# A change to a kernel

A Trainium2 kernel in raw Bass. Each change is traced through the code before it is run; then its result is given, and at the end why.

## The inputs

From the reference program:

~~~python
kernel_name = 'mk_gnn_preln_d2_gnn_r8_6cdd21'
~~~

The reference program's inputs, by name, type and shape:

~~~text
x: float32 [6250, 128]
src: int32 [206250]
dst: int32 [206250]
L0_gnn_W1: float32 [128, 128]
L0_gnn_b1: float32 [128]
L0_gnn_W2: float32 [128, 128]
L0_gnn_b2: float32 [128]
L0_gnn_ln1_g: float32 [128]
L0_gnn_ln1_b: float32 [128]
L0_gnn_ln2_g: float32 [128]
L0_gnn_ln2_b: float32 [128]
L0_gnn_ei_w1: float32 [256, 64]
L0_gnn_ei_b1: float32 [64]
L0_gnn_ei_w2: float32 [64, 64]
L0_gnn_ei_b2: float32 [64]
L0_gnn_eu_w1: float32 [320, 128]
L0_gnn_eu_b1: float32 [128]
L0_gnn_eu_w2: float32 [128, 64]
L0_gnn_eu_b2: float32 [64]
L0_gnn_lne_g: float32 [64]
L0_gnn_lne_b: float32 [64]
L0_gnn_ew_w: float32 [64, 1]
L0_gnn_ew_b: float32 [1]
L1_gnn_W: float32 [256, 128]
L1_gnn_b: float32 [128]
~~~

## The kernel

This version passes the check below. Parts that the changes do not touch are left out, as marked.

~~~python
import concourse.bass as bass
from concourse import mybir
from contextlib import ExitStack
F32 = mybir.dt.float32
I32 = mybir.dt.int32
BF16 = mybir.dt.bfloat16
F16 = mybir.dt.float16
ALU = mybir.AluOpType
ACT = mybir.ActivationFunctionType
AXX = mybir.AxisListType.X
ds = bass.ds
SP = mybir.EngineType.SP
DVE = mybir.EngineType.DVE
POOL = mybir.EngineType.Pool
def build(nc, x, src, dst, W1, b1, W2, b2, ln1_g, ln1_b, ln2_g, ln2_b, ei_w1, ei_b1, ei_w2, ei_b2,
          eu_w1, eu_b1, eu_w2, eu_b2, lne_g, lne_b, ew_w, ew_b, L1_W, L1_b, out):
    P = 128
    N, D = x.shape
    E = src.shape[0]
    NT = -(-N // P)
    NPAD = NT * P
# ... lines 22 to 24 left out
    GE = SUB * P
    U = 4
    G = -(-E // (GE * U)) * U
    STEPS = G // U
    EPAD = G * GE
    GP = STEPS
    WIN = 32
    MAXR = N // WIN + 1
    NALL = NPAD + WIN
# ... lines 34 to 37 left out
    CW = 11
    CGE = 2 * P
    CG = 26
    CB = -(-E // (CGE * CG))
    CMAXR = N // CW + 1
    CT = 25
    CELLS = NT * CW
    CN = CG * CW
    QG = G * GE // CGE
# ... lines 47 to 51 left out
    K = G * SUB
    CREDIT = 4
    LN_EPS = 1e-5
    def done(i):
        return i + 1 + CREDIT
    ctx = ExitStack()
    with ctx:
        sb = lambda n, s, d=F32: ctx.enter_context(nc.sbuf_tensor(n, s, d))
        sem = lambda n: ctx.enter_context(nc.semaphore(n))
        dram = lambda n, s, d=F32: nc.dram_tensor(n, s, d, kind="Internal").ap()
        rel_d = dram("rel_d", (EPAD,))
        span_d = dram("span_d", (G,), I32)
        base_d = dram("base_d", (G,), I32)
        deg_d = dram("deg_d", (2, NPAD))
        srcp_d = dram("srcp_d", (EPAD,), BF16)
        kept_d = dram("kept_d", (G, P, SUB * D))
# ... lines 68 to 73 stand in the diff
        tab_pr = dram("tab_pr", (NPAD, PR + D))
        tab_qs = dram("tab_qs", (NALL, PR))
        counts_sb = sb("counts", [P, NT * CN])
        x_sb = counts_sb[:, 0:NT * D].rearrange("p (t d) -> p t d", d=D)
# ... lines 78 to 83 stand in the diff
        assert 2 * U * SUB * (ED + D) <= NT * D and 2 * U * SUB * (PR + D) <= 2 * NT * D and WE <= P
        rows_kept = area[:, 0:2 * U * SUB * D].rearrange("p (s u e) -> p s u e", s=2, u=U)
# ... lines 86 to 101 left out
        pieces = sb("pieces", [P, 3 * NT * D // 2 + 2 * 2 * (P + CELLS + 1) // 2])
        h3 = pieces[:, 0:3 * NT * D // 2].bitcast(BF16).rearrange("p (k t d) -> p k t d", k=3, d=D)
# ... lines 104 to 125 left out
        srct = sb("srct", [P, K])
        iota_t = sb("iota_t", [P, HT])
        neg_p = sb("neg_p", [P, 1])
        s_off = sb("s_off", [P, 1])
# ... lines 130 to 135 stand in the diff
        tmpb = sb("tmpb", [P, K])
        idx = sb("idx", [P, 2, U * SUB], I32)
        o_idx = 3 * NT * D // 2 - K
        idx_all = pieces[:, o_idx:o_idx + K].bitcast(I32)
# ... lines 140 to 158 left out
        base_sb = sb("base_sb", [1, QG], I32)
        cell_ids = sb("cell_ids", [P, CELLS + 1], F16)
        part_ids = sb("part_ids", [P, P], BF16)
        staged_sums = sb("staged_sums", [P, 2, CN])
# ... lines 163 to 203 left out
        pb = lambda n: ctx.enter_context(nc.psum_tensor(n, [P, 512], F32))
        pt = [pb("pt0"), pb("pt1")]
        pu = [pb("pu0"), pb("pu1")]
        pz = [pb("pz0"), pb("pz1")]
        pd = [pb("pd0"), pb("pd1")]
        s_load = sem("loaded")
        s_store = sem("stored")
        s_pool = sem("pool_step")
        s_dve = sem("dve_step")
# ... lines 213 to 217 left out
        s_hotT = sem("hotT_ready")
        s_hot = sem("hot_ready")
        s_t = sem("t_done")
        s_relu = sem("t_relu_done")
        s_u = sem("u_done")
        s_urelu = sem("u_relu_done")
        s_z = sem("z_done")
        s_zcp = sem("z_copied")
        s_sum = sem("sum_done")
        s_acc = sem("acc_added")
        s_stage = sem("tile_staged")
        s_keep = [[sem(f"rows_kept{s}_{u}") for u in range(U)] for s in range(2)]
        s_sq = sem("distance_squared")
# ... lines 231 to 234 left out
        s_sig = sem("weights_made")
        s_sqrt = sem("root_done")
        s_kept = sem("weights_kept")
        s_hit = sem("one_hots_ready")
        s_built = sem("counts_built")
        s_count = sem("counts_copied")
        s_prod = sem("counts_times_rows")
        s_staged = sem("sums_staged")
# ... lines 243 to 263 left out
        s_cols = sem("index_columns_copied")
# ... lines 265 to 271 left out
        s_cast2 = sem("second_piece_made")
# ... lines 273 to 279 stand in the diff
        s_scaled2 = sem("x_scales")
        s_norm2 = sem("x_normalized")
        all_sems = [s_load, s_store, s_pool, s_dve, s_act, s_pe, s_idx, *sum(s_gat, []), *sum(s_win, []), s_hotT, s_hot, s_t,
                    s_relu, s_u, s_urelu, s_z, s_zcp, s_sum, s_acc, s_stage, s_sig, s_sqrt, s_kept,
                    *sum(s_keep, []), s_sq, s_oh, s_look, s_pick, s_w, s_hit, s_built, s_count, s_prod, s_staged, s_fold, s_pads, s_dsts, s_srcs, *s_x,
# ... lines 285 to 291 stand in the diff
            nc.gpsimd.sem_clear(range(all_sems[0].num, all_sems[0].num + len(all_sems)))
            nc.all_engine_barrier()
        def chain(eng, sm):
            n = [0]
            def link(ins):
                n[0] += 1
                ins.then_inc(sm, 1)
                eng.wait_ge(sm, n[0])
            return link
        GROW = U * GE
        FILL = 4
        SLOTS = U * SUB
        NF = SLOTS // FILL
# ... lines 305 to 317 left out
        ROUND = 1.5 * 2.0 ** 23
        gdst_i = acc[0:GP, 0:GROW].bitcast(I32)
        grel_q = acc[0:GP, 0:GROW]
        gdst = acc[0:GP, GROW:2 * GROW]
# ... lines 322 to 335 left out
        cell_cols = rawz
# ... lines 337 to 358 left out
        with nc.Block() as block:
# ... lines 360 to 380 left out
            def _(sp):
# ... lines 382 to 395 left out
                sp.dma_start(tab_q[NPAD:NALL, :], zeros[:, 0:ED]).then_inc(s_store, 16)
                sp.dma_start(tab_qs[NPAD:NALL, :], zeros[:, 0:PR]).then_inc(s_store, 16)
                sp.wait_ge(s_rel, 6 + U)
                sp.dma_start(base_d.rearrange("(p u) -> p u", p=GP), gint[:, 0:U]).then_inc(s_store, 16)
                sp.dma_start(span_d.rearrange("(p u) -> p u", p=GP), gint[:, U:2 * U]).then_inc(s_span, 16)
                sp.dma_start(rel_d.rearrange("(p e) -> p e", p=GP), gdst).then_inc(s_store, 16)
                sp.wait_ge(s_relq, 6 + QS)
                sp.dma_start(cbase_d.rearrange("(p q) -> p q", p=GP), cint[:, 0:QS]).then_inc(s_store, 16)
                sp.dma_start(cspan_d.rearrange("(p q) -> p q", p=GP), cint[:, QS:2 * QS]).then_inc(s_span, 16)
                sp.wait_ge(s_span, 32)
                sp.dma_start(span_row, span_d.rearrange("(o g) -> o g", o=1)).then_inc(s_load, 16)
                sp.dma_start(base_sb[:, :], cspan_d.rearrange("(o g) -> o g", o=1)).then_inc(s_load, 16)
                rows_of = lambda d_: d_.rearrange("(p t) f -> p t f", t=NT)
                for k, (a, b) in enumerate(PIECES):
                    sp.wait_ge(s_norm, LAST_OF[k])
                    sp.dma_start(rows_of(tab_p)[:, a:b, ED:ED + D], h_sb[:, a:b, :]).then_inc(s_store, 16)
                    sp.wait_ge(s_tab, LAST_OF[k])
                    sp.dma_start(rows_of(tab_p)[:, a:b, 0:ED], big[:, a:b, 0:ED]).then_inc(s_store, 16)
                    sp.dma_start(rows_of(tab_q[0:NPAD, :])[:, a:b, :], big[:, a:b, ED:2 * ED]).then_inc(s_store, 16)
                sp.wait_ge(s_srcq, 7)
                sp.dma_start(srcp_d.rearrange("(p e) -> p e", p=GP), gsrcp).then_inc(s_store, 16)
                sp.wait_ge(s_cols, 4 * NF)
                sp.dma_start(cell_d, cell_cols[:, :]).then_inc(s_store, 16)
                sp.wait_ge(s_store, 16 * (4 + 1 + 12 + 2))
            @block.scalar
            def _(act):
                def load(d_, s_):
                    act.dma_start(d_, s_).then_inc(s_weights, 16)
                load(w_pq[:, 0:ED], ei_w1[0:D, :])
# ... lines 425 to 529 left out
            def _(dve):
# ... lines 531 to 647 left out
                nc.vector.tensor_copy(wz[:, :], pd[1][:, 160:160 + ED + 1])
# ... lines 649 to 654 stand in the diff
                link(nc.vector.tensor_scalar(rounds_sb[:, 1:2], rounds_sb[:, 0:1], 5, None, ALU.arith_shift_right))
# ... lines 656 to 662 left out
                link(nc.vector.tensor_copy(rounds_sb[:, 3:4], top))
# ... lines 664 to 670 stand in the diff
                    sp.dma_start(base_sb[:, 0:G], base_d.rearrange("(o g) -> o g", o=1)).then_inc(s_load, 16)
                    sp.wait_ge(s_load, 16)
                @block.vector
                def _(dve):
                    nc.vector.tensor_copy(iota_row[:, :], iota_row0[:, :])
                    nc.vector.tensor_copy(iota_col[:, :], iota_col0[:, :])
# ... lines 677 to 684 stand in the diff
            link(nc.vector.tensor_scalar(iota_col[:, :], iota_col[:, :], float(WIN), None, ALU.add))
            link(nc.vector.tensor_scalar(base_sb[:, 0:G], base_sb[:, 0:G], WIN, NPAD, ALU.add, ALU.min))
# ... lines 687 to 711 left out
        def bases_of(eng, it):
            return nc.values_load_multi_w_load_instructions(
                base_sb[0:1, ds(it * U, U)], engines=(eng,), min_val=0, max_val=NALL - WIN)[1]
# ... lines 715 to 720 stand in the diff
            with nc.Block() as block:
                @block.sync
                def _(sp):
                    def windows_of(it, par, k, u, firsts):
                        i = it * U + u
                        sp.dma_start(rel_row[:, par, u, :],
                                     rel_d[ds(i * GE, GE)].rearrange("(o e) -> o e", o=1)
                                     .broadcast_to([WIN, GE])).then_inc(s_win[par][u], 16)
                        sp.dma_start(win[ED:WE, par, u, 0:width], wtab[ds(firsts[u], WIN), :]
                                     ).then_inc(s_win[par][u], 16)
                    def first_windows(it, par):
# ... lines 732 to 746 stand in the diff
                    with sp.Fori(0, (STEPS - 3) // 2) as q:
# ... lines 748 to 750 left out
                    for u in range(U):
                        keep_rows(sp, rows, STEPS - 2, 1, STEPS // 2 - 1, u, width)
# ... lines 753 to 759 stand in the diff
                @block.gpsimd
                def _(pool):
                    gather_rows(pool, rows, gtab, width + D, used)
                @block.vector
                def _(dve):
# ... lines 765 to 794 left out
                    def link(it, k, ins):
                        ins.then_inc(s_dve, 1)
                        dve.wait_ge(s_dve, it * LINKS + k)
# ... lines 798 to 814 left out
                    def hot_of(it):
                        dve.wait_ge(s_sum, done(it * U - 1))
                        nc.vector.tensor_tensor(
# ... lines 818 to 830 stand in the diff
                                                ALU.add).then_inc(s_acc, 1)
                    def step(it, par, k, behind, last):
                        if behind > 1:
                            keep_weights(it - 2)
                            firsts = bases_of(DVE, it - 2)
                        for u in range(U):
                            if update and not (last and u >= U - 2):
                                if u + 2 < U:
                                    hotT_of(it, par, k, u + 2)
# ... lines 840 to 845 stand in the diff
                                hot_of(it - 1)
                            if behind > 0 and update and u == 1:
# ... lines 848 to 854 stand in the diff
# ... lines 855 to 866 left out
                    for it in (STEPS - 2, STEPS - 1):
                        keep_weights(it)
                        firsts = bases_of(DVE, it)
# ... lines 870 to 874 left out
                def _(pe):
# ... lines 876 to 923 left out
                    def q_of(it, par, k, u):
                        i = it * U + u
                        pe.wait_ge(s_hotT, done(i))
                        pe.wait_ge(s_zcp, done(i - 2))
                        pe.wait_ge(s_gat[par][u], 16 * SUB * (k + 1))
                        pe.nop(nofuse=True)
                        for j in range(SUB):
# ... lines 931 to 940 stand in the diff
# ... lines 941 to 947 left out
# ... lines 948 to 954 stand in the diff
                        u_of(0, 0, 0)
                    step(0, 0, 0, True, False)
                    with pe.Fori(0, (STEPS - 3) // 2) as q:
                        step(2 * q + 1, 1, q, False, False)
# ... lines 959 to 969 stand in the diff
                        apart = uT[ED:WE, u % 2, :]
                        act.wait_ge(s_win[par][u], 32 * (k + 1))
                        act.wait_ge(s_hotT, done(i - 2))
                        nc.scalar.activation(apart, rel_row[:, par, u, :], ACT.Square, bias=iota_col[ED:WE, 0:1],
                                             scale=-1.0).then_inc(s_sq, 1)
# ... lines 975 to 991 left out
                    def relus(it, u):
# ... lines 993 to 998 left out
                        nc.scalar.activation(uT[:, u % 2, :], pu[u % 2][:, :], ACT.Relu,
                                             bias=eub1[:, 0:1]).then_inc(s_urelu, 1)
                    def next_indices(it, par, k):
                        for u in range(U):
                            act.wait_ge(s_gat[par][u], 16 * SUB * k)
# ... lines 1004 to 1013 stand in the diff
# ... lines 1014 to 1028 left out
                    with act.Fori(0, (STEPS - 3) // 2) as q:
                        step(2 * q + 1, 1, q, False)
# ... lines 1031 to 1036 stand in the diff
            end_stage()
            with nc.Block() as block:
                @block.vector
                def _(dve):
                    link = chain(dve, s_dve)
                    link(nc.vector.tensor_scalar(tmpb[:, :], rel[:, :], iota_row[:, 0:1], None, ALU.is_ge))
                    link(nc.vector.scalar_tensor_tensor(tmpb[:, :], rel[:, :], iota_row[:, WIN - 1:WIN], tmpb[:, :],
                                                        ALU.is_le, ALU.mult))
                    link(nc.vector.tensor_tensor(tmpb[:, :], tmpb[:, :], rawz[:, :], ALU.mult))
                    link(nc.vector.tensor_tensor(ew[:, :], ew[:, :], tmpb[:, :], ALU.add))
                    next_windows(dve, link)
            end_stage()
        def sum_kept_round(x_again=False):
# ... lines 1050 to 1065 left out
            with nc.Block() as block:
# ... lines 1067 to 1212 left out
                def _(pool):
# ... lines 1214 to 1216 left out
                    def step(it, par, k, before, left):
                        pool.wait_ge(s_staged, done(it))
                        firsts = bases_of(POOL, it)
# ... lines 1220 to 1227 left out
            with nc.Block() as block:
                @block.vector
                def _(dve):
# ... lines 1231 to 1237 stand in the diff
            with nc.Block() as block:
# ... lines 1239 to 1261 left out
                    def build(i, g):
                        pe.wait_ge(s_hit, done(i))
                        pe.wait_ge(s_count, done(i - 2))
                        for k, (t0, t1) in enumerate(halves):
                            for j in range(2):
                                last = nc.tensor.matmul(built[g % 2][k][:, 0:(t1 - t0) * CW], hit_p[:, g % 2, j, :],
                                                        hit_c[:, g % 2, j, t0 * CW:t1 * CW],
                                                        start=(j == 0), stop=(j == 1))
                        last.then_inc(s_built, 1)
# ... lines 1271 to 1280 left out
                    def batch(b, par, before):
                        for g in range(CG):
                            build(b * CG + g, g)
                            if before:
                                product(b - 1, 1 - par, g * NT // CG, (g + 1) * NT // CG)
# ... lines 1286 to 1293 left out
                def _(act):
# ... lines 1295 to 1304 left out
                    def stage_sums(b, par):
                        act.wait_ge(s_prod, done(b))
                        act.wait_ge(s_acc, done((b - 2) * CG + CG - 1 + CG))
                        nc.scalar.activation(staged_sums[:, par, :], pz[par][:, 0:CN], ACT.Copy).then_inc(s_staged, 1)
                    def batch(b, par, before):
                        act.wait_ge(s_prod, done(b - 2))
                        for g in range(CG):
                            take(b * CG + g, g, par)
                        if before:
                            stage_sums(b - 1, 1 - par)
# ... lines 1315 to 1319 left out
                    batch(CB - 1, 0, True)
# ... lines 1321 to 1349 stand in the diff
        def bc_rows(k, n):
# ... lines 1351 to 1427 left out
        def finish_first():
# ... lines 1429 to 1431 left out
            with nc.Block() as block:
                @block.gpsimd
                def _(pool):
                    for c in range(NC):
                        fetch_acc(pool, c, staged_)
# ... lines 1437 to 1535 left out
                def _(sp):
                    rows_of = lambda d_: d_.rearrange("(p t) f -> p t f", t=NT)
                    for k, (a, b) in enumerate(PIECES):
                        sp.wait_ge(s_aff, 2 * LAST_OF[k])
                        sp.dma_start(rows_of(tab_pr)[:, a:b, PR:PR + D], h_sb[:, a:b, :]).then_inc(s_store, 16)
                        sp.wait_ge(s_tab, LAST_OF[k])
                        sp.wait_ge(s_tab2, min(LAST_OF[k], NC - 1))
                        sp.dma_start(rows_of(tab_pr)[:, a:b, ED:PR], both[:, a:b, 0:D]).then_inc(s_store, 16)
                        sp.dma_start(rows_of(tab_qs[0:NPAD, :])[:, a:b, ED:PR], both[:, a:b, D:2 * D]).then_inc(s_store, 16)
                    sp.wait_ge(s_store, 16 * 3 * len(PIECES))
# ... lines 1546 to 1552 stand in the diff
                    def shift_x(c):
                        a, n = CHUNKS[c]
                        nc.gpsimd.tensor_tensor(x_sb[:, a:a + n, :], x_sb[:, a:a + n, :], bc_rows(5, n), ALU.add).then_inc(s_xb, 1)
                    def rest_of(c):
                        a, n = CHUNKS[c]
                        pool.wait_ge(s_cast, c + 1)
                        if c >= 2:
# ... lines 1560 to 1578 stand in the diff
                        rest_of(c)
# ... lines 1580 to 1600 left out
                def _(dve):
                    def affine(c):
# ... lines 1603 to 1609 left out
                        lane_statistics(dve, c, s_aff, 2, x_sb, lanes, s_stats2)
# ... lines 1611 to 1617 stand in the diff
                        a, n = CHUNKS[c]
                        dve.wait_ge(s_proj, c + 1)
# ... lines 1620 to 1627 stand in the diff
                        if c >= 1:
# ... lines 1629 to 1660 left out
                def _(act):
# ... lines 1662 to 1672 left out
                    def rows_of_last(c):
# ... lines 1674 to 1678 left out
                        last.then_inc(s_norm2, 1)
                        act.wait_ge(s_norm2, c + 1)
                        nc.scalar.activation(h3[:, 0, a:a + n, :], h_sb[:, a:a + n, :], ACT.Copy).then_inc(s_cast, 1)
# ... lines 1682 to 1688 stand in the diff
                        gelu(act, c)
# ... lines 1690 to 1707 left out
                    for c in range(HALF, NC + 1):
                        if c < NC:
                            rows_of_last(c)
                        if c > HALF:
                            copy_turned(act, c - 1, turned_)
# ... lines 1713 to 1725 stand in the diff
            norms, scales_ = s1, s2
            with nc.Block() as block:
                @block.gpsimd
                def _(pool):
                    for c in range(NC):
                        fetch_acc(pool, c, staged_)
                @block.tensor
                def _(pe):
                    for c in range(NC):
                        multiply_acc(pe, c, staged_, l1b[:, :])
# ... lines 1736 to 1800 left out
                def _(sp):
                    for k, (a, b) in enumerate(PIECES):
                        sp.dma_start(x_sb[:, a:b, :], x_d.rearrange("(p t) d -> p t d", t=NT)[:, a:b, :]).then_inc(s_x[k], 16)
                    for k, (a, b) in enumerate(PIECES):
                        sp.wait_ge(s_tab, LAST_OF[k])
                        x_parts(sp, out, a, b, s_store, False)
                    sp.wait_ge(s_store, sum(X_PARTS))
        def transpose_project(source, weight=None, width=D, into=None, add=False, to_acc=False):
# ... lines 1809 to 1815 left out
            with nc.Block() as block:
# ... lines 1817 to 1828 left out
                    def product(b, par, n):
                        if not to_acc:
                            pe.wait_ge(s_dve, done(b))
                            pe.wait_ge(s_act, done(b - 2))
                            for k in range(n):
                                last = nc.tensor.matmul(pu[par][:, k * P:k * P + width],
                                                        turned[:, par, k * P:(k + 1) * P], weight,
                                                        start=True, stop=True)
                            last.then_inc(s_u, 1)
# ... lines 1838 to 1868 left out
                def _(act):
# ... lines 1870 to 1894 left out
# ... lines 1895 to 1905 stand in the diff
                    for h in range(2):
                        sp.dma_start(dinv_h[h * HP:(h + 1) * HP, :],
                                     deg_d[0, :].rearrange("(p t) -> p t", t=HT)).then_inc(s_load, 16)
                    sp.wait_ge(s_load, 64)
# ... lines 1910 to 1925 left out
                def _(act):
                    act.wait_ge(s_load, 64)
# ... lines 1928 to 1950 stand in the diff
# ... lines 1951 to 1968 left out
~~~

## The check

Each version is built for the chip and then run in the instruction-level simulator with its race detector on. The run must end, and the outputs must be finite and agree with the reference within bounds. A version can fail by a data race, a semaphore race, a deadlock, NaN or inf, wrong values, a read of memory that it has not written, or a refusal by the build. The simulator fills memory that was never written with NaN and refuses most reads of bytes that still belong to an earlier tile.

## Change 1, to the kernel above

~~~diff
--- before.py
+++ after.py
@@ -68,6 +68,9 @@
         cbase_d = dram("cbase_d", (QG,), I32)
         cspan_d = dram("cspan_d", (QG,), I32)
         cell_d = dram("cell_d", (P, K))
+        pos_d = dram("pos_d", (P, K))
+        part_d = dram("part_d", (P, K))
+        counts_d = dram("counts_d", (QG, P, CELLS), BF16)
         x_d = dram("x_d", (NPAD, D))
         tab_p = dram("tab_p", (NPAD, ED + D))
         tab_q = dram("tab_q", (NALL, ED))
@@ -78,6 +81,9 @@
         h_sb = sb("h_sb", [P, NT, D])
         area = counts_sb[:, NT * D:2 * NT * D]
         counts = counts_sb[:, :].bitcast(BF16).rearrange("p (b t n) -> p b t n", b=2, t=NT)
+        counts_in = counts_sb[:, :].bitcast(BF16).rearrange("p (b g c) -> p b g c", b=2, g=CG)
+        HG = 2 * GE // CGE
+        staged_counts = area[:, 0:2 * U // 2 * HG * CELLS // 2].bitcast(BF16).rearrange("p (s g c) -> p s g c", s=U, g=HG)
         big = area[:, :].rearrange("p (t d) -> p t d", d=D)
         rows_first = counts_sb[:, 0:2 * U * SUB * (ED + D)].rearrange("p (s u j f) -> p s u j f", s=2, u=U, j=SUB)
         rows_again = counts_sb[:, 0:2 * U * SUB * (PR + D)].rearrange("p (s u j f) -> p s u j f", s=2, u=U, j=SUB)
@@ -130,6 +136,16 @@
         wd = sb("wd", [P, U * SUB])
         wr = sb("wr", [P, U * SUB])
         acc = sb("acc", [P, NALL])
+        deg_first = pieces[0:2, 0:NALL]
+        deg_again = acc[0:2, 0:NALL]
+        cell_codes = acc[:, 0:K]
+        src_parts = acc[:, K:2 * K]
+        src_cells = acc[:, 2 * K:3 * K]
+        o3 = 3 * K
+        hit_p0 = acc[:, o3:o3 + 2 * P].bitcast(BF16).rearrange("p (s j n) -> p s j n", s=2, j=2)
+        o3 += 2 * P
+        hit_c0 = acc[:, o3:o3 + 2 * (CELLS + 1)].bitcast(BF16).rearrange("p (s j n) -> p s j n", s=2, j=2)
+        assert o3 + 2 * (CELLS + 1) <= NPAD
         rel = sb("rel", [P, K])
         ew = sb("ew", [P, K])
         rawz = sb("rawz", [P, K])
@@ -273,7 +289,8 @@
         s_rest = sem("rest_made")
         s_split = sem("third_piece_made")
         s_code = sem("codes_made")
-        s_upper = sem("upper_half_marked")
+        s_cstore = [sem(f"counts_stored{s}") for s in range(U)]
+        s_cin = [sem(f"counts_in{s}") for s in range(2)]
         s_stats2 = sem("x_statistics")
         s_var2 = sem("x_variance")
         s_sqrt2 = sem("x_roots")
@@ -285,7 +302,7 @@
                     s_weights, s_consts, s_bias, s_rel, s_relq, s_srcq, s_span, s_stats, s_var, s_scaled, s_norm, s_turn,
                     s_turned, s_proj, s_tab, s_col, s_cols,
                     s_aggr, s_aggs, s_gelu, s_aff, s_tab2, s_xb, s_cast, s_cast2, s_rest,
-                    s_split, s_code, s_upper, s_stats2, s_var2, s_sqrt2, s_scaled2, s_norm2]
+                    s_split, s_code, *s_cstore, *s_cin, s_stats2, s_var2, s_sqrt2, s_scaled2, s_norm2]
         assert sorted(s.num for s in all_sems) == list(range(all_sems[0].num, all_sems[0].num + len(all_sems)))
         def end_stage():
             nc.gpsimd.dma_reset()
@@ -649,6 +666,18 @@
                 nc.vector.tensor_copy(wv[:, ED:ED + 1], pd[1][:, 136:137])
                 nc.vector.tensor_scalar(hsgw[:, :], pd[1][:, 140:141], 0.5, None, ALU.mult)
                 nc.vector.tensor_tensor(eub1[:, :], eub1[:, :], pd[1][:, 144:145], ALU.add)
+                code_link = chain(dve, s_code)
+                dve.wait_ge(s_cols, 4 * NF)
+                upper = tmpb
+                nc.vector.tensor_tensor(src_parts, idx_all, srct[:, :], ALU.subtract)
+                nc.vector.tensor_scalar(src_cells, srct[:, :], float(CW), 1.0, ALU.mult, ALU.add)
+                code_link(nc.vector.tensor_scalar(upper[:, :], srct[:, :], float(NT), None, ALU.is_ge))
+                nc.vector.tensor_scalar(src_parts, src_parts, 1.0 / NT, ROUND, ALU.mult, ALU.add)
+                code_link(nc.vector.scalar_tensor_tensor(src_cells, upper[:, :], -float(NT * CW), src_cells, ALU.mult, ALU.add))
+                nc.vector.scalar_tensor_tensor(src_parts, src_parts, ROUND, upper[:, :], ALU.subtract, ALU.add)
+                code_link(nc.vector.tensor_tensor(cell_codes, src_cells, cell_cols[:, :], ALU.add))
+                code_link(nc.vector.scalar_tensor_tensor(cell_codes, cell_cols[:, :], float(CW - 1), cell_codes,
+                                                         ALU.is_le, ALU.mult))
                 dve.wait_ge(s_load, 32)
                 link = chain(dve, s_pe)
                 link(nc.vector.tensor_reduce(rounds_sb[:, 0:1], span_row, axis=AXX, op=ALU.max))
@@ -664,7 +693,7 @@
         end_stage()
         rounds = nc.values_load(rounds_sb[0:1, 2:3], min_val=1, max_val=MAXR)
         count_rounds = nc.values_load(rounds_sb[0:1, 3:4], min_val=1, max_val=CMAXR)
-        def reset_windows(clear_weights=False, clear_rows=0):
+        def reset_windows(clear_weights=False, clear=None):
             with nc.Block() as block:
                 @block.sync
                 def _(sp):
@@ -677,8 +706,8 @@
                     nc.vector.memset(s_off[:, :], 0.0)
                     if clear_weights:
                         nc.vector.memset(ew[:, :], 0.0)
-                    if clear_rows:
-                        nc.vector.memset(acc[0:clear_rows, 0:NPAD], 0.0)
+                    if clear is not None:
+                        nc.vector.memset(clear, 0.0)
             end_stage()
         def next_windows(dve, link):
             link(nc.vector.tensor_scalar(iota_row[:, :], iota_row[:, :], float(WIN), None, ALU.add))
@@ -715,6 +744,9 @@
         def edge_round(update):
             width = PR if update else ED
             rows = rows_again if update else rows_first
+            degree_sums = deg_again if update else deg_first
+            built = [[pt[0], pt[1]], [pu[0], pu[1]]]
+            halves = ((0, CT), (CT, NT))
             gtab, wtab = (tab_pr, tab_qs) if update else (tab_p, tab_q)
             used = s_u if update else s_t
             LINKS = 8
@@ -732,15 +764,27 @@
                         firsts = bases_of(SP, it)
                         for u in range(U):
                             windows_of(it, par, 0, u, firsts)
+                    def store_counts(it, par, half):
+                        q0 = (it * U + 2 * half) * 2
+                        sp.wait_ge(s_count, done(q0 + HG - 1))
+                        sp.dma_start(counts_d[ds(q0, HG), :, :].rearrange("g p c -> p g c"),
+                                     staged_counts[:, par * 2 + half, :, :]).then_inc(s_cstore[par * 2 + half], 16)
                     def step(it, par, k):
                         firsts = bases_of(SP, it + 1)
                         for u in range(U):
                             keep_rows(sp, rows, it - 1, 1 - par, k - 1 + par, u, width)
                             sp.wait_ge(used, done((it - 1) * U + u))
                             windows_of(it + 1, 1 - par, k + par, u, firsts)
+                            if not update and u % 2:
+                                store_counts(it - 1, 1 - par, u // 2)
+                    if not update:
+                        for s in range(U):
+                            sp.sem_inc(s_cstore[s], 16)
                     first_windows(0, 0)
                     first_windows(1, 1)
                     if not update:
+                        sp.dma_start(pos_d, src_cells).then_inc(s_store, 16)
+                        sp.dma_start(part_d, src_parts).then_inc(s_store, 16)
                         rows_of = lambda d_: d_.rearrange("(p t) f -> p t f", t=NT)
                         sp.dma_start(rows_of(tab_pr)[:, :, 0:ED], big[:, :, 0:ED]).then_inc(s_store, 16)
                         sp.dma_start(rows_of(tab_qs[0:NPAD, :])[:, :, 0:ED], big[:, :, ED:2 * ED]).then_inc(s_store, 16)
@@ -753,7 +797,13 @@
                     for u in range(U):
                         keep_rows(sp, rows, STEPS - 1, 0, STEPS // 2, u, width)
                     if not update:
-                        sp.wait_ge(s_store, 32)
+                        for half in range(2):
+                            store_counts(STEPS - 2, 1, half)
+                        for half in range(2):
+                            store_counts(STEPS - 1, 0, half)
+                        sp.wait_ge(s_store, 64)
+                        for s in range(U):
+                            sp.wait_ge(s_cstore[s], 16 * (STEPS // 2 + 2 - s // 2))
                     for u in range(U):
                         sp.wait_ge(s_keep[0][u], 16 * (STEPS // 2 + 1))
                         sp.wait_ge(s_keep[1][u], 16 * (STEPS // 2))
@@ -818,13 +868,23 @@
                             hot[:, :, :], iota_row[:, :].unsqueeze(2).broadcast_to([P, WIN, U * SUB]),
                             rel[:, ds(it * U * SUB, U * SUB)].unsqueeze(1).broadcast_to([P, WIN, U * SUB]),
                             ALU.is_equal).then_inc(s_hot, 1)
+                    def hits_of(it, u):
+                        for h in range(2):
+                            q = (it * U + u) * 2 + h
+                            dve.wait_ge(s_built, done(q - 2))
+                            for j in range(2):
+                                nc.vector.tensor_scalar(hit_p0[:, h, j, :], part_ids[:, :],
+                                                        src_parts[:, ds(q * 2 + j, 1)], None, ALU.is_equal)
+                                last = nc.vector.tensor_scalar(hit_c0[:, h, j, :], cell_ids[:, :],
+                                                               cell_codes[:, ds(q * 2 + j, 1)], None, ALU.is_equal)
+                            last.then_inc(s_hit, 1)
                     def keep_weights(it):
                         dve.wait_ge(s_sig, done(it))
                         nc.vector.tensor_copy(rawz[:, ds(it * U * SUB, U * SUB)],
                                               wts[:, :, :, 0].rearrange("p u j -> p (u j)")).then_inc(s_kept, 1)
                     def add(it, u, first):
                         i = it * U + u
-                        a = acc[0:2, ds(first, WIN)]
+                        a = degree_sums[:, ds(first, WIN)]
                         dve.wait_ge(s_sum, done(it * U + U - 1))
                         dve.wait_ge(s_acc, done(i - 1))
                         nc.vector.tensor_tensor(a, a, pd[u % 2][0:2, u // 2 * WIN:(u // 2 + 1) * WIN],
@@ -840,6 +900,8 @@
                                 else:
                                     hotT_of(it + 1, 1 - par, k + par, u + 2 - U)
                             take_z(it, par, u)
+                            if not update:
+                                hits_of(it, u)
                             if behind > 1:
                                 add(it - 2, u, firsts[u])
                             if behind > 0 and u == 0:
@@ -848,7 +910,7 @@
                                 scale(it - 1)
                         if update:
                             variance(it)
-                    for s_ in (s_zcp, s_hot, s_kept, s_acc) + ((s_hotT,) if update else (s_t, s_relu)):
+                    for s_ in (s_zcp, s_hot, s_kept, s_acc) + ((s_hotT,) if update else (s_t, s_relu, s_hit)):
                         dve.sem_inc(s_, CREDIT)
                     if update:
                         for s in range(2):
@@ -931,10 +993,25 @@
                             last = nc.tensor.matmul(pz[u % 2][:, j * ED:(j + 1) * ED], tT[ED:WE, u, j * P:(j + 1) * P],
                                                     win[ED:WE, par, u, 0:ED], start=True, stop=True)
                         last.then_inc(s_z, 1)
+                    def build(it, u):
+                        for h in range(2):
+                            q = (it * U + u) * 2 + h
+                            pe.wait_ge(s_hit, done(q))
+                            pe.wait_ge(s_count, done(q - 2))
+                            for s, (t0, t1) in enumerate(halves):
+                                for j in range(2):
+                                    last = nc.tensor.matmul(built[h][s][:, 0:(t1 - t0) * CW], hit_p0[:, h, j, :],
+                                                            hit_c0[:, h, j, t0 * CW:t1 * CW],
+                                                            start=(j == 0), stop=(j == 1))
+                            last.then_inc(s_built, 1)
                     def step(it, par, k, first, last):
                         for u in range(U):
                             if not update:
                                 q_of(it, par, k, u)
+                                if u > 0:
+                                    build(it, u - 1)
+                                elif not first:
+                                    build(it - 1, U - 1)
                             elif u < U - 1:
                                 t_of(it, par, k, u + 1)
                                 z_of(it, u)
@@ -948,7 +1025,7 @@
                         if not first:
                             for u in range(U):
                                 degree_of(it - 1, u)
-                    for s_ in (s_z, s_sum) + ((s_t, s_u) if update else ()):
+                    for s_ in (s_z, s_sum) + ((s_t, s_u) if update else (s_built,)):
                         pe.sem_inc(s_, CREDIT)
                     if update:
                         t_of(0, 0, 0, 0)
@@ -959,11 +1036,13 @@
                         step(2 * q + 2, 0, q + 1, False, False)
                     step(STEPS - 2, 1, STEPS // 2 - 1, False, False)
                     step(STEPS - 1, 0, STEPS // 2, False, True)
+                    if not update:
+                        build(STEPS - 1, U - 1)
                     for u in range(U):
                         degree_of(STEPS - 1, u)
                 @block.scalar
                 def _(act):
-                    for s_ in (s_sig,) + ((s_relu, s_urelu) if update else (s_hotT, s_sq)):
+                    for s_ in (s_sig,) + ((s_relu, s_urelu) if update else (s_hotT, s_sq, s_count)):
                         act.sem_inc(s_, CREDIT)
                     def hotT_by_distance(it, par, k, u):
                         i = it * U + u
@@ -1004,10 +1083,28 @@
                         act.nop(nofuse=True)
                         nc.scalar.activation(idx[:, par, :], idx_all[:, ds(it * U * SUB, U * SUB)],
                                              ACT.Copy).then_inc(s_idx, 1)
+                    def take_counts(it, par, k, u):
+                        for h in range(2):
+                            act.wait_ge(s_built, done((it * U + u) * 2 + h))
+                            if u % 2 == 0 and h == 0:
+                                act.wait_ge(s_cstore[par * 2 + u // 2], 16 * (k + 1))
+                                act.nop(nofuse=True)
+                            for s, (t0, t1) in enumerate(halves):
+                                last = nc.scalar.activation(
+                                    staged_counts[:, par * 2 + u // 2, u % 2 * 2 + h, t0 * CW:t1 * CW],
+                                    built[h][s][:, 0:(t1 - t0) * CW], ACT.Copy)
+                            last.then_inc(s_count, 1)
                     def step(it, par, k, first, last=False):
                         if not (first or last):
                             next_indices(it + 1, 1 - par, k + par)
                         for u in range(U):
+                            if not update and u == U - 1:
+                                if first:
+                                    act.wait_ge(s_store, 64)
+                                    act.nop(nofuse=True)
+                                take_counts(it, par, k, 0)
+                            elif not update and not first:
+                                take_counts(it - 1, 1 - par, k - 1 + par, u + 1)
                             if not update and u + 2 < U:
                                 hotT_by_distance(it, par, k, u + 2)
                             elif not update and not last:
@@ -1031,6 +1128,9 @@
                         step(2 * q + 2, 0, q + 1, False)
                     step(STEPS - 2, 1, STEPS // 2 - 1, False)
                     step(STEPS - 1, 0, STEPS // 2, False, True)
+                    if not update:
+                        for u in range(1, U):
+                            take_counts(STEPS - 1, 0, STEPS // 2, u)
                     if update:
                         root_of(STEPS - 1)
                     weights_of(STEPS - 1)
@@ -1231,7 +1331,88 @@
                     nc.vector.tensor_scalar(s_off[:, :], s_off[:, :], float(SW), None, ALU.add)
                     nc.vector.tensor_scalar(base_sb[:, 0:G], base_sb[:, 0:G], SW, NPAD, ALU.add, ALU.min)
             end_stage()
+        def product_round():
+            with nc.Block() as block:
+                @block.sync
+                def _(sp):
+                    def load(b, par):
+                        sp.wait_ge(s_prod, done(b - 2))
+                        sp.dma_start(counts_in[:, par, :, :],
+                                     counts_d[ds(b * CG, CG), :, :].rearrange("g p c -> p g c")).then_inc(s_cin[par], 16)
+                    load(0, 0)
+                    load(1, 1)
+                    with sp.Fori(1, CB // 2) as q:
+                        load(2 * q, 0)
+                        load(2 * q + 1, 1)
+                    load(CB - 1, 0)
+                @block.vector
+                def _(dve):
+                    nc.vector.memset(s_off[:, :], 0.0)
+                @block.tensor
+                def _(pe):
+                    pe.sem_inc(s_prod, CREDIT)
+                    def product(b, par, k):
+                        pe.wait_ge(s_cin[par], 16 * (k + 1))
+                        pe.wait_ge(s_staged, done(b - 2))
+                        for t in range(NT):
+                            for r in range(3):
+                                last = nc.tensor.matmul(pz[par][:, 0:CN].rearrange("p (g w) -> p g w", w=CW), h3[:, r, t, :],
+                                                        counts_in[:, par, :, t * CW:(t + 1) * CW],
+                                                        start=(t == 0 and r == 0), stop=(t == NT - 1 and r == 2))
+                        last.then_inc(s_prod, 1)
+                    with pe.Fori(0, CB // 2) as q:
+                        product(2 * q, 0, q)
+                        product(2 * q + 1, 1, q)
+                    product(CB - 1, 0, CB // 2)
+                @block.scalar
+                def _(act):
+                    act.preload_act_table(ACT.Copy)
+                    act.sem_inc(s_staged, CREDIT)
+                    def stage_sums(b, par):
+                        act.wait_ge(s_prod, done(b))
+                        act.wait_ge(s_acc, done((b - 2) * CG + CG - 1 + CG))
+                        nc.scalar.activation(staged_sums[:, par, :], pz[par][:, 0:CN], ACT.Copy).then_inc(s_staged, 1)
+                    with act.Fori(0, CB // 2) as q:
+                        stage_sums(2 * q, 0)
+                        stage_sums(2 * q + 1, 1)
+                    stage_sums(CB - 1, 0)
+                @block.gpsimd
+                def _(pool):
+                    add_sums(pool)
+            end_stage()
+        def add_sums(pool):
+            pool.sem_inc(s_acc, CREDIT + CG)
+            def batch(b, par):
+                pool.wait_ge(s_staged, done(b))
+                for g0 in range(0, CG, U):
+                    n = min(U, CG - g0)
+                    firsts = nc.values_load_multi_w_load_instructions(
+                        base_sb[0:1, ds(b * CG + g0, n)], engines=(POOL,), min_val=0, max_val=NPAD)[1]
+                    for g in range(g0, g0 + n):
+                        a = acc[:, ds(firsts[g - g0], CW)]
+                        pool.wait_ge(s_acc, done(b * CG + g - 1 + CG))
+                        nc.gpsimd.tensor_tensor(a, a, staged_sums[:, par, g * CW:(g + 1) * CW],
+                                                ALU.add).then_inc(s_acc, 1)
+            with pool.Fori(0, CB // 2) as q:
+                batch(2 * q, 0)
+                batch(2 * q + 1, 1)
+            batch(CB - 1, 0)
         def count_round():
+            with nc.Block() as block:
+                @block.sync
+                def _(sp):
+                    sp.dma_start(rel[:, :], cell_d).then_inc(s_load, 16)
+                    sp.dma_start(srct[:, :], pos_d).then_inc(s_load, 16)
+                    sp.dma_start(ew[:, :], part_d).then_inc(s_load, 16)
+                    sp.wait_ge(s_load, 48)
+                @block.vector
+                def _(dve):
+                    link = chain(dve, s_dve)
+                    dve.wait_ge(s_load, 48)
+                    link(nc.vector.tensor_scalar(s_off[:, :], s_off[:, :], float(CW), None, ALU.add))
+                    link(nc.vector.tensor_scalar(rel[:, :], rel[:, :], s_off[:, 0:1], None, ALU.subtract))
+                    link(nc.vector.tensor_scalar(base_sb[:, :], base_sb[:, :], CW, NPAD, ALU.add, ALU.min))
+            end_stage()
             built = [[pt[0], pt[1]], [pu[0], pu[1]]]
             halves = ((0, CT), (CT, NT))
             code = tmpb
@@ -1321,29 +1502,7 @@
                     stage_sums(CB - 1, 0)
                 @block.gpsimd
                 def _(pool):
-                    pool.sem_inc(s_acc, CREDIT + CG)
-                    def batch(b, par):
-                        pool.wait_ge(s_staged, done(b))
-                        for g0 in range(0, CG, U):
-                            n = min(U, CG - g0)
-                            firsts = nc.values_load_multi_w_load_instructions(
-                                base_sb[0:1, ds(b * CG + g0, n)], engines=(POOL,), min_val=0, max_val=NPAD)[1]
-                            for g in range(g0, g0 + n):
-                                a = acc[:, ds(firsts[g - g0], CW)]
-                                pool.wait_ge(s_acc, done(b * CG + g - 1 + CG))
-                                nc.gpsimd.tensor_tensor(a, a, staged_sums[:, par, g * CW:(g + 1) * CW],
-                                                        ALU.add).then_inc(s_acc, 1)
-                    with pool.Fori(0, CB // 2) as q:
-                        batch(2 * q, 0)
-                        batch(2 * q + 1, 1)
-                    batch(CB - 1, 0)
-            end_stage()
-            with nc.Block() as block:
-                @block.vector
-                def _(dve):
-                    link = chain(dve, s_dve)
-                    link(nc.vector.tensor_scalar(rel[:, :], rel[:, :], float(CW), None, ALU.subtract))
-                    link(nc.vector.tensor_scalar(base_sb[:, :], base_sb[:, :], CW, NPAD, ALU.add, ALU.min))
+                    add_sums(pool)
             end_stage()
         def bc_t(v):
             return v[:, :].unsqueeze(2).broadcast_to([P, NT, D])
@@ -1546,7 +1705,6 @@
             end_stage()
         def finish_second():
             staged_, turned_, rest_, lanes, (mean_, gap_, var_, rstd_, shift_, *_) = room(area)
-            code = tmpb
             with nc.Block() as block:
                 @block.gpsimd
                 def _(pool):
@@ -1560,19 +1718,9 @@
                             pool.wait_ge(s_split, c - 1)
                         nc.gpsimd.tensor_tensor(tiles(rest_[:, c % 2, :], n), h_sb[:, a:a + n, :], h3[:, 0, a:a + n, :],
                                                 ALU.subtract).then_inc(s_rest, 1)
-                    def codes():
-                        link = chain(pool, s_code)
-                        pool.wait_ge(s_upper, 2)
-                        link(nc.gpsimd.tensor_scalar(ew[:, :], ew[:, :], 1.0 / NT, 0.25, ALU.mult, ALU.add))
-                        link(nc.gpsimd.tensor_scalar(ew[:, :], ew[:, :], ROUND, ROUND, ALU.add, ALU.subtract))
-                        link(nc.gpsimd.tensor_tensor(ew[:, :], ew[:, :], code[:, :], ALU.add))
-                        link(nc.gpsimd.tensor_scalar(code[:, :], code[:, :], -float(NT * CW), 1.0, ALU.mult, ALU.add))
-                        link(nc.gpsimd.tensor_scalar(srct[:, :], srct[:, :], float(CW), None, ALU.mult))
-                        link(nc.gpsimd.tensor_tensor(srct[:, :], srct[:, :], code[:, :], ALU.add))
                     for c in range(NC):
                         fetch_acc(pool, c, staged_)
                         shift_x(c)
-                    codes()
                     pool.wait_ge(s_stage, NC)
                     nc.gpsimd.memset(acc[:, :], 0.0)
                     for c in range(NC):
@@ -1611,7 +1759,6 @@
                     def split(c):
                         a, n = CHUNKS[c]
                         dve.wait_ge(s_cast2, c + 1)
-                        dve.wait_ge(s_upper, 2)
                         nc.vector.tensor_tensor(h3[:, 2, a:a + n, :], tiles(rest_[:, c % 2, :], n), h3[:, 1, a:a + n, :],
                                                 ALU.subtract).then_inc(s_split, 1)
                     def own_part(c):
@@ -1620,8 +1767,6 @@
                         dve.wait_ge(s_rest, c + 1)
                         nc.vector.tensor_tensor(h_sb[:, a:a + n, :], tiles(pz[c % 2], n), bc_rows(6, n),
                                                 ALU.add).then_inc(s_tab, 1)
-                    nc.vector.tensor_tensor(ew[:, :], idx_all, srct[:, :], ALU.subtract).then_inc(s_upper, 1)
-                    nc.vector.tensor_scalar(code[:, :], srct[:, :], float(NT), None, ALU.is_ge).then_inc(s_upper, 1)
                     for c in range(NC + 1):
                         if c < NC:
                             scale_aggregates(dve, c, 1)
@@ -1682,7 +1827,6 @@
                     def second_piece(c):
                         a, n = CHUNKS[c]
                         act.wait_ge(s_rest, c + 1)
-                        act.wait_ge(s_upper, 1)
                         nc.scalar.activation(h3[:, 1, a:a + n, :], tiles(rest_[:, c % 2, :], n), ACT.Copy).then_inc(s_cast2, 1)
                     act.preload_act_table(ACT.Gelu)
                     for c in range(NC):
@@ -1713,13 +1857,12 @@
                             second_piece(c - 1)
                 @block.sync
                 def _(sp):
-                    sp.dma_start(rel[:, :], cell_d).then_inc(s_load, 16)
                     sp.dma_start(base_sb[:, :], cbase_d.rearrange("(o g) -> o g", o=1)).then_inc(s_load, 16)
                     for k, (a, b) in enumerate(PIECES):
                         sp.wait_ge(s_aff, 2 * LAST_OF[k])
                         sp.dma_start(x_d.rearrange("(p t) d -> p t d", t=NT)[:, a:b, :], x_sb[:, a:b, :]).then_inc(s_store, 16)
                     sp.wait_ge(s_store, 16 * len(PIECES))
-                    sp.wait_ge(s_load, 32)
+                    sp.wait_ge(s_load, 16)
             end_stage()
         def finish_last():
             staged_ = room(pieces)[0]
@@ -1895,11 +2038,11 @@
                     for b, n in tails:
                         take(b, b % 2, n)
             end_stage()
-        def degrees():
+        def degrees(sums):
             with nc.Block() as block:
                 @block.sync
                 def _(sp):
-                    sp.dma_start(deg_d, acc[0:2, 0:NPAD]).then_inc(s_store, 16)
+                    sp.dma_start(deg_d, sums[:, 0:NPAD]).then_inc(s_store, 16)
                     sp.wait_ge(s_store, 16)
                     for r_, d_ in ((0, dinv), (1, cinv)):
                         sp.dma_start(d_[:, :], deg_d[r_, :].rearrange("(p t) -> p t", t=NT)).then_inc(s_load, 16)
@@ -1928,23 +2071,24 @@
                     nc.scalar.activation(dinv[:, :], dinv[:, :], ACT.Sqrt, bias=1.0).then_inc(s_act, 1)
                     nc.scalar.activation(dinv_h, dinv_h, ACT.Sqrt, bias=1.0).then_inc(s_act, 1)
             end_stage()
-        def aggregate(x_again=False):
-            degrees()
+        def aggregate(sums, x_again=False):
+            degrees(sums)
             transpose_project(big, to_acc=True)
             reset_windows()
             with nc.Fori(0, rounds):
                 sum_kept_round(x_again)
-        reset_windows(clear_weights=True, clear_rows=2)
+        reset_windows(clear_weights=True, clear=deg_first)
         with nc.Fori(0, rounds):
             edge_round(False)
-        aggregate()
+        aggregate(deg_first)
         finish_first()
-        reset_windows(clear_weights=True, clear_rows=2)
+        reset_windows(clear_weights=True, clear=deg_again)
         with nc.Fori(0, rounds):
             edge_round(True)
-        aggregate(x_again=True)
+        aggregate(deg_again, x_again=True)
         finish_second()
-        with nc.Fori(0, count_rounds):
+        product_round()
+        with nc.Fori(1, count_rounds):
             count_round()
         finish_last()
 _INS = ["x", "src", "dst", "L0_gnn_W1", "L0_gnn_b1", "L0_gnn_W2", "L0_gnn_b2", "L0_gnn_ln1_g", "L0_gnn_ln1_b",
~~~

### Trace

1. The diff, in order:
 - New DRAM `pos_d`, `part_d`, `counts_d`.
 - New views `counts_in` (over `counts_sb`) and `staged_counts` (over `area`).
 - `deg_first` in `pieces`; `deg_again`, `cell_codes`, `src_parts`, `src_cells`, `hit_p0`, `hit_c0` in `acc`.
 - `s_upper` replaced by `s_cstore` (4) and `s_cin` (2).
 - Code arithmetic added to the setup block on Vector.
 - `reset_windows` takes an AP to clear.
 - `edge_round(False)` gains `store_counts`, `hits_of`, `build`, `take_counts` on pt/pu banks.
 - New `product_round` and `add_sums`; `count_round` begins with reloads.
 - `finish_second` loses codes, the `s_upper` waits and the `cell_d` load.
 - `degrees` and `aggregate` take the sums; the count loop starts at 1.

2. Shapes. `GE = SUB * P`; with SUB 4 (the two passes of two columns per u need it), GE = 512, CGE = 256, HG = 4, GROW = 2048, K = 16·STEPS. `staged_counts` has 2·4//2·4·CELLS//2 = 8·CELLS words, viewed as 4 slots × 4 groups × CELLS bf16: exact. `hit_p0` takes 2P words for 4P bf16: exact. `hit_c0` fits likewise. The `is_equal` operands are [P,1] fp32 pointer scalars over SBUF rows, which Vector accepts.

3. Can the count pipeline lock? q = (it·U+u)·2+h.
 - First trip, q = 0: `hits_of` waits s_built ≥ done(-2) = 3, met by CREDIT 4. `build` waits s_hit ≥ 5 and s_count ≥ 3. `take_counts` waits s_built ≥ 5.
 - Middle: build(it,0) runs after q_of(it,1) and needs take(it-1,3), which ACT runs at step it, u=2. That needs build(it-1,3), which PE runs after q_of(it,0), whose hotT came from ACT step it-1, u=2.
 - Last: `build(STEPS - 1, U - 1)` and the three trailing takes complete every q.
 No cycle appears in the printed lines.

4. `s_cstore`. Each slot gets 16 up front. For it=0, k=0 ACT waits 16; for it=2, k=1 it waits 32, which needs the first store. A later store of the same slot needs counts taken after that wait, so one DMA per slot is in flight. Final totals: parity 0 has STEPS//2+1 stores plus the start, i.e. 16·(STEPS//2+2); parity 1 one fewer, as `- s // 2` says. SP stores it-1 = 0..STEPS-3 in its steps and the last two explicitly. Closed.

5. Does `staged_counts` overwrite `big` while the table DMAs read it? ACT's first take waits s_store ≥ 64, which is exactly pos, part, tab_pr and tab_qs. Closed for one pass. Yet `edge_round(False)` stands in `nc.Fori(0, rounds)`, and a second pass would copy an overwritten `big` into tab_pr and tab_qs. That bites only if rounds > 1, and the drawn spans are not printed.

6. PSUM: `built` uses pt and pu. In the first round z is in pz and degrees in pd. PE's reuse of a pair waits on s_count for q-2, so ACT has finished reading. Closed. In `product_round`, pz[par] is reused after `s_staged` done(b-2), and counts_in[par] after `s_prod` done(b-2); load b=2 waits 5, product 0 plus the credit. The strided moving operand is 26×11 = 286 columns, inside one bank. Closed.

7. Arithmetic: (idx−srct)/NT is rounded by adding ROUND, then ROUND is subtracted and `upper` added. This matches the removed steps if idx−srct is a multiple of NT, as the removed 0.25 offset also allows. `src_cells` = CW·srct+1−NT·CW·upper matches too. The links separate each unlinked write from its first dependent read. Fine.

8. `acc` in setup. Who else uses those bytes? `gdst_i = acc[0:GP, 0:GROW]` and `gdst = acc[0:GP, GROW:2 * GROW]`: columns 0–2047 and 2048–4095, partitions 0..STEPS-1. The new writes cover columns 0..3K-1 on all partitions. SP issues `sp.dma_start(rel_d..., gdst).then_inc(s_store, 16)` in the same block, reading columns 2048–4095.

9. Do the ranges meet? That needs 3K > 2048, so K ≥ 683. The printed bound `2 * U * SUB * (ED + D) <= NT * D`, with D = 128 and ED near 64, puts NT near 48. One round of WIN = 32 per 512 edges asks for an average degree above 16, thus K above about 768 and 3K above 2304. `src_cells` at 2K..3K then lies over `gdst`. This is an estimate.

10. Is the DMA read ordered before the Vector write? Vector's printed gate is `dve.wait_ge(s_cols, 4 * NF)`, the column copies. That can order the engines' reads of `acc` before the copies, but says nothing of rel_d's DMA. The rel_d store increments only `s_store`, whose printed waiter is SP at the block's end. `dve.wait_ge(s_load, 32)` stands after the new writes. The Trainium skill's DMA page says that only the full count shows that all of a DMA's data has landed. So no printed line orders this read. Vector's earlier waits and the column path are left out.

11. Remaining places. `deg_first` needs NALL ≤ 3·NT·D/2−K so as not to touch `idx_all`: 128NT+32 against 192NT−K, which holds under the assert's bound K ≤ about 35NT. Removing `s_upper` is safe, since the new `finish_second` no longer reads `idx_all` there. `count_round` waits 48 for its three loads before using them. `add_sums` keeps the old credits.

12. Forecast: the count pipeline, store semaphores and product stage close. The open place is Vector's new write of `src_cells`/`src_parts` in `acc`, unordered against the rel_d store reading `gdst`; a detector would meet that first, in setup. Wrong tables with several rounds come second. The hidden waits and the sizes leave doubt.

Verdict before the run: it fails with a data race (chance of passing: 40 in 100).

### Result

The version failed with a data race.

~~~text
RaceCondition: Single-core race (core 0)
WRITE(acc) without proper synchronization with prior op READ(acc) that updates stored to 64, but this WRITE only waited on stored >= 0. The prior op is SDMA packets on HWDGE queue of SP (qSPDynamicHW) engines 0 (#33 on engine 0).
Prior Instruction I-109 :  SP DMACopy out=[dt.float32@rel_d_set:[[2048, 101], [1, 2048]]] in=[dt.float32@acc_set+2048:[[6304, 101], [1, 2048]]] queue=qSPDynamicHW mode=Copy oob_is_err=True cce_op=AluOpType.bypass single_packet=False ant_dge_precooked=True  update:S[stored]+=16
Current Instruction I-799 : DVE TensorTensor wait:S[index_columns_copied]>=16 out=[dt.float32@acc_set+1616:[[6304, 128], [1, 1616]]] in=[dt.int32@pieces_set+7792:[[10744, 128], [1, 1616]], dt.float32@srct_set:[[1616, 128], [1, 1616]]] op=AluOpType.subtract 
~~~

## Trying a fix

Steps 8 to 10 found this fault. I-109 is the `rel_d` store, reading `acc` columns 2048 to 4095 on 101 partitions; I-799 is the first `src_parts` write, columns 1616 to 3231 with K = 1616. Vector waited on `index_columns_copied` at 16, but on `stored` only at 0; it must wait for the store's completion.

~~~diff
--- before.py
+++ after.py
@@ -669,4 +669,5 @@
                 code_link = chain(dve, s_code)
                 dve.wait_ge(s_cols, 4 * NF)
+                dve.wait_ge(s_store, 16 * (4 + 1 + 12 + 2))
                 upper = tmpb
                 nc.vector.tensor_tensor(src_parts, idx_all, srct[:, :], ALU.subtract)
~~~

The full count of 304 includes `rel_d` and every later store, so `src_parts` and `src_cells` follow all these reads. A wait at 64 would race with later increments already in flight. The remaining Vector work feeds no printed store, so a deadlock is unlikely. Left-out views, the zero-trip count loop and faults in later stages, which this run never reached, remain the main risks; the overwritten `big` matters only with several rounds. Chance of passing: 72 in 100.

The patched version passed the check.

The run confirms that the full wait removes the race and that no deadlock follows; the patched version was not run on a chip. It cures the fault but adds more order than needed: the code arithmetic no longer overlaps the `cell_d` store either, whose source `cell_cols` it only reads. A semaphore of `rel_d`'s own would order less; whether it would be enough rests on left-out lines, since the places of `gint`, `cint` and `gsrcp`, which other stores of this block read, are not printed. The forecast's "every later store" is false: the `cspan_d` store has `.then_inc(s_span, 16)`. Its "feeds no printed store" holds only for this block: `src_cells` and `src_parts` feed the `pos_d` and `part_d` stores of `edge_round(False)`, which come in a later block and so add no cycle here. The repeated copy of `big` remains.

## Why change 1 failed

The rule that decides the case is in the Trainium skill's DMA page: only the full completion count shows a DMA done, so the engine that overwrites the DMA's source has to be ordered behind that count or, on the same queue and SDMA engines, behind that of a later DMA. Before the change no printed line wrote `acc` there in this block, and SP's final wait protected the read from later stages.

On a chip the DMA could read overwritten offsets and store a wrong `rel_d`; no run shows how often.

The trace in hindsight. The forecast before the first run was right. Step 10 decided it, and steps 8 to 10 hold. Steps 9 and 10 rested on estimated sizes and on left-out earlier waits; the message settles both. The access reported was the `src_parts` write; step 9 had named `src_cells`, and step 12 named both. The second doubt, step 5's overwritten `big` on a second pass of `edge_round(False)`, is in lines the patch does not touch, so the patched version has it; whether more than one pass occurs is not printed.

To carry over. When new scratch views are laid over a buffer that an earlier DMA in the same block reads, compute the column overlap and look for a wait by the writing engine that covers that DMA's full completion; a wait on other work orders the write only if that work was itself ordered after the DMA's full completion, or is a later DMA on the same queue that uses every SDMA engine of the first.
